# A change to a kernel

A Trainium2 kernel in Tile. Each change is traced through the code before it is run; then its result is given, and at the end why.

## The inputs

The reference program's inputs, by name, type and shape:

~~~text
x: float32 [3327, 256]
adj: float32 [3327, 3327]
L0_gnn_W: float32 [256, 256]
L0_gnn_b: float32 [256]
L1_gnn_W_proj: float32 [256, 256]
L1_gnn_b_proj: float32 [256]
L1_gnn_W_gcn: float32 [256, 256]
L1_gnn_b_gcn: float32 [256]
L2_gnn_W: float32 [256, 256]
L3_gnn_W1: float32 [64, 256]
L3_gnn_W2: float32 [64, 64]
L3_gnn_W3: float32 [64, 256]
L3_gnn_U1: float32 [2, 256, 256]
L3_gnn_U2: float32 [2, 256, 256]
L3_gnn_ln_g: float32 [256]
L3_gnn_ln_b: float32 [256]
~~~

## The kernel

This version passes the check below. Parts that the changes do not touch are left out, as marked.

~~~python
# ... lines 1 to 3 stand in the diff
from concourse import mybir
from concourse.masks import make_identity
from concourse._compat import with_exitstack
F32 = mybir.dt.float32
I32 = mybir.dt.int32
I16 = mybir.dt.int16
U8 = mybir.dt.uint8
BF16 = mybir.dt.bfloat16
AF = mybir.ActivationFunctionType
ALU = mybir.AluOpType
AX = mybir.AxisListType
PSUM = bass.MemoryType.PSUM
N = 3327
D = 256
DA = 64
P = 128
T = 26
NP = T * P
LAST = N - (T - 1) * P
NC = D // P
TOPK = 700
TOP_P = 0.9
# ... lines 26 to 31 stand in the diff
    tc: tile.TileContext,
    x: bass.AP,
    adj: bass.AP,
    adj_t: bass.AP,
    w0t: bass.AP,
    b0: bass.AP,
    wp: bass.AP,
    bp: bass.AP,
    wg: bass.AP,
    bg: bass.AP,
    w2t: bass.AP,
    a1t: bass.AP,
    a2t: bass.AP,
    a3t: bass.AP,
    u1t: bass.AP,
    u2t: bass.AP,
    ln_g: bass.AP,
    ln_b: bass.AP,
    out: bass.AP,
):
# ... lines 52 to 66 stand in the diff
    def transposed(src, pool, name, relu=False):
        pt = ps_tr.tile([P, 4, P], F32, tag="tr", name=f"pt_{name}")
        for c in range(NC):
            nc.tensor.transpose(pt[:, c, :], src[:, c * P : (c + 1) * P], ident)
        dst = pool.tile([P, NC, P], F32, tag="xT", name=f"xT_{name}")
        nc.scalar.activation(dst, pt[:, :NC, :], AF.Relu if relu else AF.Copy)
        return dst
    def search(es, t_bits, top_bit, measure, target, pool, name):
        n = len(es)
        for b in range(top_bit, -1, -1):
            cand = pool.tile([P, 2], I32, tag="cand", name=f"cand_{name}_{b}")
            nc.vector.tensor_scalar(cand[:, :n], t_bits[:, :n], 1 << b, None, ALU.bitwise_or)
            got = pool.tile([P, 2], F32, tag="got", name=f"got_{name}_{b}")
            for j, e in enumerate(es):
                measure(e, cand[:, j : j + 1].bitcast(F32), got[:, j : j + 1])
            reached = pool.tile([P, 2], I32, tag="reached", name=f"reached_{name}_{b}")
            nc.vector.tensor_tensor(reached[:, :n], got[:, :n], target[:, :n], ALU.is_ge)
            nc.vector.scalar_tensor_tensor(
                t_bits[:, :n], reached[:, :n], b, t_bits[:, :n],
                ALU.logical_shift_left, ALU.bitwise_or,
            )
    def keep_first(e, t, n_tied, eq, rank):
# ... lines 89 to 114 stand in the diff
        wpool = lctx.enter_context(tc.tile_pool(name="wpool", bufs=1))
        slabs = lctx.enter_context(tc.tile_pool(name="slabs", bufs=3))
        work = lctx.enter_context(tc.tile_pool(name="work", bufs=3))
        small = lctx.enter_context(tc.tile_pool(name="small", bufs=4))
        xs = xp.tile([P, T, D], F32, name="xs")
        nc.gpsimd.memset(xs[:, T - 1, :], 0.0)
        half = (T - 1) // 2
        for a, b in ((0, half), (half, T - 1)):
            nc.sync.dma_start(
                xs[:, a:b, :], x[a * P : b * P, :].rearrange("(t p) d -> p t d", p=P)
            )
        nc.sync.dma_start(xs[:LAST, T - 1, :], x[(T - 1) * P :, :])
        def weight(src, name):
            w = wpool.tile([P, NC, D], F32, name=name)
            nc.scalar.dma_start(w, src.rearrange("(c p) e -> p c e", p=P))
            return w
        def row(src, pool, name):
            r = pool.tile([P, D], F32, name=name)
            nc.scalar.dma_start(r, src.partition_broadcast(P))
            return r
        w0s, wps, wgs, w2s = (weight(w, n) for w, n in ((w0t, "w0s"), (wp, "wps"), (wg, "wgs"), (w2t, "w2s")))
        b0s, bps, bgs = (row(b, wpool, n) for b, n in ((b0, "b0s"), (bp, "bps"), (bg, "bgs")))
        counts = xp.tile([P, T], F32, name="counts")
        def load_slab(m, name):
            s = slabs.tile([P, T, P], F32, tag="slab", name=f"slab_{name}_{m}")
            nc.sync.dma_start(s, adj_t[m])
            return s
        def slab_times(s, rhs, width, name):
            acc = ps_acc.tile([P, 512], F32, tag="acc", name=f"acc_{name}")
            for k in range(T):
                nc.tensor.matmul(
                    acc[:, :width], s[:, k, :], rhs[:, k, :width], start=(k == 0), stop=(k == T - 1)
                )
            return acc
        mv = [xp.tile([P, T, 2], F32, name=f"mv{i}") for i in range(4)]
        rstd = [xp.tile([P, T], F32, name=f"rstd{i}") for i in range(4)]
        def row_stats(layer, m):
            st = small.tile([P, 6], F32, tag="st", name=f"st_{layer}_{m}")
            nc.vector.bn_stats(st, xs[:, m, :])
            nc.vector.bn_aggr(mv[layer][:, m, :], st)
        def finish_stats(layer):
            r = rstd[layer]
            nc.vector.tensor_scalar(r, mv[layer][:, :, 1], EPS, None, ALU.add)
            nc.scalar.activation(r, r, AF.Sqrt)
            nc.vector.reciprocal(r, r)
        def normalised(layer, m, dst):
            nc.vector.tensor_scalar(
                dst, xs[:, m, :], mv[layer][:, m, 0:1], rstd[layer][:, m : m + 1],
                ALU.subtract, ALU.mult,
            )
        def normed_T(layer, m):
            xn = work.tile([P, D], F32, tag="xn", name=f"xn_{layer}_{m}")
            normalised(layer, m, xn)
            return transposed(xn, work, f"{layer}_{m}", relu=True)
        def project(hT, w, name):
            acc = ps_acc.tile([P, 512], F32, tag="acc", name=f"prj_{name}")
            for c in range(NC):
                nc.tensor.matmul(acc[:, :D], hT[:, c, :], w[:, c, :], start=(c == 0), stop=(c == NC - 1))
            return acc[:, :D]
        for m in range(T):
            row_stats(0, m)
        finish_stats(0)
        rhs0 = xp.tile([P, T, D + 1], F32, tag="rhs", name="rhs0")
        nc.gpsimd.memset(rhs0[:, :, D : D + 1], 1.0)
        for m in range(T):
            pr = project(normed_T(0, m), w0s, f"0_{m}")
            nc.vector.tensor_tensor(rhs0[:, m, :D], pr, b0s, ALU.add)
        for m in range(T):
            s = load_slab(m, "0")
            acc = slab_times(s, rhs0, D + 1, f"l0_{m}")
            pos = work.tile([P, T, P], BF16, tag="pos", name=f"pos_{m}", bufs=2)
# ... lines 186 to 194 stand in the diff
        finish_stats(1)
        nc.vector.reciprocal(rinv, rs)
        nc.scalar.activation(dinv, rs, AF.Sqrt)
# ... lines 198 to 207 stand in the diff
        for m in range(T):
            pr = project(normed_T(1, m), wps, f"1_{m}")
            h2 = work.tile([P, D], F32, tag="h2", name=f"h2_{m}")
            nc.vector.tensor_tensor(h2, pr, bps, ALU.add)
            nc.scalar.activation(h2, h2, AF.Tanh)
            pr2 = project(transposed(h2, work, f"h2_{m}"), wgs, f"1g_{m}")
            nc.vector.tensor_copy(rhs1[:, m, :D], pr2)
        def finish1(m, acc):
            y = work.tile([P, D], F32, tag="y", name=f"y1_{m}")
            nc.vector.tensor_tensor(y, acc[:, :D], bgs, ALU.add)
            nc.vector.scalar_tensor_tensor(xs[:, m, :], y, 0.0, xs[:, m, :], ALU.max, ALU.add)
        def filtered(a):
            nc.vector.scalar_tensor_tensor(a, a, 0.0, a, ALU.max, ALU.mult)
            nc.scalar.activation(a, a, AF.Tanh)
        most_v = nc.values_load(flag[0:1, 0:1])
        with tc.If(most_v > TOPK) as cmp:
            with tc.tile_pool(name="tk", bufs=2) as tk, tc.tile_pool(name="tk1", bufs=1) as tk1:
                junk = tk1.tile([P, NP], U8, name="tk_junk")
                eq = tk1.tile([P, NP], U8, name="tk_eq")
                rank = tk1.tile([P, NP], I16, name="tk_rank")
                k_all = tk1.tile([P, 2], F32, name="k_all")
                nc.vector.memset(k_all, float(TOPK))
                def count(e, t, c):
                    nc.vector.tensor_scalar(junk, e, t, None, ALU.is_ge, ALU.add, accum_out=c)
                for m in range(T):
                    n = P if m < T - 1 else LAST
                    e = tk.tile([P, NP], F32, tag="tk_e", name=f"tk_e_{m}")
                    if n < P:
                        nc.gpsimd.memset(e, 0.0)
                    else:
                        nc.gpsimd.memset(e[:, N:], 0.0)
                    nc.sync.dma_start(e[:n, :N], adj[m * P : m * P + n, :])
                    filtered(e)
                    t_bits = tk.tile([P, 2], I32, tag="tk_t", name=f"tk_t_{m}")
                    nc.vector.memset(t_bits, 0)
                    search([e], t_bits, 29, count, k_all, small, f"tk_{m}")
                    t = t_bits[:, 0:1].bitcast(F32)
                    nc.vector.tensor_scalar(eq, e, t, None, ALU.is_equal)
                    above = small.tile([P, 1], F32, tag="above", name=f"tk_above_{m}")
                    nc.vector.tensor_scalar(junk, e, t, None, ALU.is_gt, ALU.add, accum_out=above)
                    nc.vector.scalar_tensor_tensor(e, e, t, e, ALU.is_gt, ALU.mult)
# ... lines 249 to 255 stand in the diff
                filtered(s.rearrange("p k m -> p (k m)"))
                finish1(m, slab_times(s, rhs1, D, f"l1_{m}"))
        for m in range(T):
            row_stats(2, m)
        finish_stats(2)
        rhs2 = xp.tile([P, T, D + 1], F32, tag="rhs", name="rhs2")
        for m in range(T):
            pr = project(normed_T(2, m), w2s, f"2_{m}")
            nc.vector.tensor_scalar(rhs2[:, m, :D], pr, dinv[:, m : m + 1], None, ALU.mult)
        for m in range(T):
            s = load_slab(m, "2")
            acc = slab_times(s, rhs2, D, f"l2_{m}")
            y = work.tile([P, D], F32, tag="y", name=f"y2_{m}")
            nc.vector.tensor_tensor(y, acc[:, :D], rhs2[:, m, :D], ALU.add)
            nc.vector.tensor_scalar(y, y, dinv[:, m : m + 1], 0.0, ALU.mult, ALU.max)
            nc.vector.tensor_tensor(xs[:, m, :], xs[:, m, :], y, ALU.add)
# ... lines 272 to 451 stand in the diff
    import concourse.tile as _tile
    from concourse import mybir as _mybir
    from concourse.bass_utils import run_bass_kernel_spmd as _run
    a = {k: _np.asarray(v) for k, v in inputs.items()}
    padded = _np.zeros((NP, NP), a["adj"].dtype)
    padded[:N, :N] = a["adj"]
    given = {
        "x": a["x"],
        "adj": a["adj"],
        "adj_t": padded.reshape(T, P, T, P).transpose(0, 3, 2, 1),
        "w0t": a["L0_gnn_W"].T,
        "b0": a["L0_gnn_b"],
        "wp": a["L1_gnn_W_proj"],
        "bp": a["L1_gnn_b_proj"],
        "wg": a["L1_gnn_W_gcn"],
        "bg": a["L1_gnn_b_gcn"],
        "w2t": a["L2_gnn_W"].T,
        "a1t": a["L3_gnn_W1"].T,
        "a2t": a["L3_gnn_W2"].T,
        "a3t": a["L3_gnn_W3"].T,
        "u1t": a["L3_gnn_U1"].transpose(0, 2, 1),
        "u2t": a["L3_gnn_U2"].transpose(0, 2, 1),
# ... lines 474 to 478 left out
    for name, v in given.items():
        v = _np.ascontiguousarray(v)
        arrays[f"in_{name}_dram"] = v
        args.append(
            nc.dram_tensor(f"in_{name}_dram", v.shape, _mybir.dt.from_np(v.dtype), kind="ExternalInput").ap()
        )
    args.append(nc.dram_tensor("out_0_dram", (N, D), _mybir.dt.float32, kind="ExternalOutput").ap())
# ... lines 486 to 489 left out
~~~

## The check

Each version is built for the chip and then run in the instruction-level simulator with its race detector on. The run must end, and the outputs must be finite and agree with the reference within bounds. A version can fail by a data race, a semaphore race, a deadlock, NaN or inf, wrong values, a read of memory that it has not written, or a refusal by the build. The simulator fills memory that was never written with NaN and refuses most reads of bytes that still belong to an earlier tile. Tile gives a tile its slot at its first write; tiles of one tag take their slots in the order in which the code first writes them, while other ready work may be reordered; a deadlock over slots is found when the kernel is built.

## Change 1, to the kernel above

~~~diff
--- before.py
+++ after.py
@@ -1,3 +1,4 @@
+import math
 from contextlib import ExitStack
 import concourse.bass as bass
 import concourse.tile as tile
@@ -26,6 +27,11 @@
 EPS = 1e-5
 LOW = 12
 HIGH = T - LOW
+Z90 = 1.2815516
+PDF90 = 0.1754983
+AIM = 20.0
+ROUNDS = 5
+ROUNDING = 4e-6
 @with_exitstack
 def kernel_body(
     ctx: ExitStack,
@@ -52,15 +58,17 @@
     nc = tc.nc
     const = ctx.enter_context(tc.tile_pool(name="const", bufs=1))
     ps_tr = ctx.enter_context(tc.tile_pool(name="ps_tr", bufs=2, space=PSUM))
-    ps_acc = ctx.enter_context(tc.tile_pool(name="ps_acc", bufs=3, space=PSUM))
-    ps_row = ctx.enter_context(tc.tile_pool(name="ps_row", bufs=3, space=PSUM))
+    ps_acc = ctx.enter_context(tc.tile_pool(name="ps_acc", bufs=2, space=PSUM))
+    ps_row = ctx.enter_context(tc.tile_pool(name="ps_row", bufs=2, space=PSUM))
     dram = ctx.enter_context(tc.tile_pool(name="dram", bufs=1, space=bass.MemoryType.DRAM))
     ident = const.tile([P, P], F32, name="ident")
     make_identity(nc, ident)
     ones = const.tile([P, 1], F32, name="ones")
     nc.gpsimd.memset(ones, 1.0)
     x3_dram = dram.tile([P, T, D], F32, name="x3_dram")
-    h3 = const.tile([P, T, D + 1], F32, name="h3")
+    z_dram = dram.tile([P, T, D], F32, name="z_dram")
+    hT_dram = dram.tile([P, T, NC, P], F32, name="hT_dram")
+    h3 = const.tile([P, T, D], F32, name="h3")
     rs = const.tile([P, T], F32, name="rs")
     rinv = const.tile([P, T], F32, name="rinv")
     dinv = const.tile([P, T], F32, name="dinv")
@@ -89,26 +97,31 @@
         nc.vector.tensor_tensor_scan(rank, eq, eq, 0.0, ALU.add, ALU.max)
         nc.vector.scalar_tensor_tensor(eq, rank, n_tied, eq, ALU.is_lt, ALU.mult)
         nc.vector.scalar_tensor_tensor(e, eq, t, e, ALU.mult, ALU.add)
-    def rows_times(e, rhs, width, pool, name):
-        acc = ps_acc.tile([P, 512], F32, tag="acc", name=f"acc_{name}")
-        groups = [range(g, min(g + 4, T)) for g in range(0, T, 4)]
+    GROUPS = [range(g, min(g + 4, T)) for g in range(0, T, 4)]
+    def rows_times_steps(acc, e, rhs, pool, name):
+        width = rhs.shape[2]
         def turn(g):
             pt = ps_tr.tile([P, 4, P], F32, tag="tr", name=f"pt_{name}_{g}")
-            blocks = groups[g]
+            blocks = GROUPS[g]
             for j, k in enumerate(blocks):
                 nc.tensor.transpose(pt[:, j, :], e[:, k * P : (k + 1) * P], ident)
-            eT = pool.tile([P, 4, P], F32, tag="eT", name=f"eT_{name}_{g}")
-            nc.scalar.copy(eT[:, : len(blocks), :], pt[:, : len(blocks), :])
+            eT = pool.tile([P, 4, P], F32, tag="eT", name=f"eT_{name}_{g}", bufs=3)
+            with tc.high_priority():
+                nc.scalar.copy(eT[:, : len(blocks), :], pt[:, : len(blocks), :])
             return eT
-        nxt = turn(0)
-        for g, blocks in enumerate(groups):
-            eT = nxt
-            if g + 1 < len(groups):
-                nxt = turn(g + 1)
+        ready = [turn(0), turn(1)]
+        for g, blocks in enumerate(GROUPS):
+            if g + 2 < len(GROUPS):
+                ready.append(turn(g + 2))
             for j, k in enumerate(blocks):
                 nc.tensor.matmul(
-                    acc[:, :width], eT[:, j, :], rhs[:, k, :width], start=(k == 0), stop=(k == T - 1)
+                    acc[:, :width], ready[g][:, j, :], rhs[:, k, :], start=(k == 0), stop=(k == T - 1)
                 )
+            yield g
+    def rows_times(e, rhs, pool, name):
+        acc = ps_acc.tile([P, 512], F32, tag="acc", name=f"acc_{name}")
+        for _ in rows_times_steps(acc, e, rhs, pool, name):
+            pass
         return acc
     with ExitStack() as lctx:
         xp = lctx.enter_context(tc.tile_pool(name="xp", bufs=1))
@@ -186,9 +199,9 @@
             nc.vector.tensor_scalar(pos, s, 0.0, None, ALU.is_gt)
             part = work.tile([P, P], F32, tag="part", name=f"part_{m}")
             nc.vector.tensor_reduce(part, pos.rearrange("p k m -> p m k"), AX.X, ALU.add)
-            pc = ps_row.tile([P, 512], F32, tag="row", name=f"pc_{m}")
-            nc.tensor.matmul(pc[:, :1], part, ones, start=True, stop=True)
-            nc.vector.tensor_copy(counts[:, m : m + 1], pc[:, :1])
+            pc = ps_row.tile([P, 2, 512], F32, tag="row", name=f"pc_{m}")
+            nc.tensor.matmul(pc[:, 0, :1], part, ones, start=True, stop=True)
+            nc.vector.tensor_copy(counts[:, m : m + 1], pc[:, 0, :1])
             nc.vector.tensor_tensor(xs[:, m, :], xs[:, m, :], acc[:, :D], ALU.add)
             nc.vector.tensor_scalar(rs[:, m : m + 1], acc[:, D : D + 1], 1.0, None, ALU.add)
             row_stats(1, m)
@@ -198,10 +211,10 @@
         nc.vector.reciprocal(dinv, dinv)
         most = small.tile([P, 1], F32, name="most")
         nc.vector.tensor_reduce(most, counts, AX.X, ALU.max)
-        pm = ps_row.tile([P, 512], F32, tag="row", name="pm")
-        nc.tensor.transpose(pm[:1, :P], most, ident)
+        pm = ps_row.tile([P, 2, 512], F32, tag="row", name="pm")
+        nc.tensor.transpose(pm[:1, 0, :P], most, ident)
         most1 = small.tile([1, 1], F32, name="most1")
-        nc.vector.tensor_reduce(most1, pm[:1, :P], AX.X, ALU.max)
+        nc.vector.tensor_reduce(most1, pm[:1, 0, :P], AX.X, ALU.max)
         flag = xp.tile([1, 1], I32, name="flag")
         nc.vector.tensor_copy(flag, most1)
         rhs1 = xp.tile([P, T, D + 1], F32, tag="rhs", name="rhs1")
@@ -249,7 +262,7 @@
                     tied = small.tile([P, 1], F32, tag="tied", name=f"tk_tied_{m}")
                     nc.vector.tensor_scalar(tied, above, -1.0, TOPK + 1.0, ALU.mult, ALU.add)
                     keep_first(e, t, tied, eq, rank)
-                    finish1(m, rows_times(e, rhs1, D, work, f"tk_{m}"))
+                    finish1(m, rows_times(e, rhs1[:, :, :D], work, f"tk_{m}"))
         with cmp.Else():
             for m in range(T):
                 s = load_slab(m, "1")
@@ -272,180 +285,457 @@
             nc.scalar.dma_start(x3_dram[:, m, :], xs[:, m, :])
             row_stats(3, m)
         finish_stats(3)
-        nc.gpsimd.memset(h3[:, :, D : D + 1], 1.0)
-        for m in range(T):
-            normalised(3, m, h3[:, m, :D])
-            nc.vector.tensor_scalar(h3[:, m, :D], h3[:, m, :D], 0.0, None, ALU.max)
+        for m in range(T):
+            normalised(3, m, h3[:, m, :])
+            nc.vector.tensor_scalar(h3[:, m, :], h3[:, m, :], 0.0, None, ALU.max)
+    def only_exp_and_ln():
+        tc.keep_in_program_order(nc.scalar.preload_act_table_set("natural_log_exp_and_others"))
+    only_exp_and_ln()
     big = ctx.enter_context(tc.tile_pool(name="big", bufs=1))
     keys = ctx.enter_context(tc.tile_pool(name="keys", bufs=2))
     ep = ctx.enter_context(tc.tile_pool(name="ep", bufs=3))
-    slabs3 = ctx.enter_context(tc.tile_pool(name="slabs3", bufs=2))
-    w3 = ctx.enter_context(tc.tile_pool(name="w3", bufs=3))
+    slabs3 = ctx.enter_context(tc.tile_pool(name="slabs3", bufs=3))
+    w3 = ctx.enter_context(tc.tile_pool(name="w3", bufs=2))
     sm3 = ctx.enter_context(tc.tile_pool(name="sm3", bufs=4))
-    xf1 = big.tile([P, T, D], F32, name="xf1")
-    xa1 = big.tile([P, T, D + 1], F32, name="xa1")
-    nc.gpsimd.memset(xa1[:, :, D : D + 1], 1.0)
-    junk = big.tile([P, NP], U8, name="junk")
-    eq = big.tile([P, NP], U8, name="eq")
-    rank = big.tile([P, NP], I16, name="rank")
-    a1s = big.tile([P, NC, DA], F32, name="a1s")
+    fs = big.tile([P, T, D], F32, name="fs")
+    vs = big.tile([P, T, D], F32, name="vs")
+    qT = big.tile([P, T * P], F32, name="qT")
+    QUARTERS = (0, 7, 14, 20, 26)
+    w = big.tile([P, 7 * P], F32, name="w")
+    junk = w.bitcast(U8)[:, :NP]
+    junk_a = big.tile([P, NP], U8, name="junk_a")
+    def column(value, name):
+        c = big.tile([P, 1], F32, name=name)
+        nc.gpsimd.memset(c, value)
+        return c
+    tiny = column(1e-5, "tiny")
+    ln_z = column(math.log(Z90), "ln_z")
+    eps3 = column(EPS, "eps3")
+    a1s = sm3.tile([P, NC, DA], F32, name="a1s", bufs=1)
     nc.scalar.dma_start(a1s, a1t.rearrange("(c p) e -> p c e", p=P))
-    a2s = big.tile([DA, 2, DA], F32, name="a2s")
+    a2s = sm3.tile([DA, DA], F32, name="a2s", bufs=1)
+    nc.scalar.dma_start(a2s, a2t)
     a3s = big.tile([P, NC, 2, DA], F32, name="a3s")
     for i in range(2):
-        nc.scalar.dma_start(a2s[:, i, :], a2t)
         nc.scalar.dma_start(a3s[:, :, i, :], a3t.rearrange("(c p) e -> p c e", p=P))
     u1s = big.tile([P, 2, NC, D], F32, name="u1s")
     nc.scalar.dma_start(u1s, u1t.rearrange("s (c p) e -> p s c e", p=P))
-    u2s = big.tile([P, 2, NC, D], F32, name="u2s")
-    nc.scalar.dma_start(u2s, u2t.rearrange("s (c p) e -> p s c e", p=P))
+    u2s = big.tile([P, NC, 2, D], F32, name="u2s")
+    for i in range(2):
+        nc.scalar.dma_start(u2s[:, :, i, :], u2t[i].rearrange("(c p) e -> p c e", p=P))
     gs = big.tile([P, D], F32, name="gs")
     nc.scalar.dma_start(gs, ln_g.partition_broadcast(P))
     bs = big.tile([P, D], F32, name="bs")
     nc.scalar.dma_start(bs, ln_b.partition_broadcast(P))
-    def add_keys(kT, xT, m):
-        pk = ps_acc.tile([P, 512], F32, tag="acc", name=f"pk_{kT.name}_{m}")
+    a12s = big.tile([P, NC, 2, DA], F32, name="a12s")
+    pw = ps_tr.tile([P, 4, P], F32, tag="tr", name="pt_w1")
+    for c in range(NC):
+        nc.tensor.transpose(pw[:DA, c, :], a1s[:, c, :], ident)
+    w1s = w3.tile([DA, NC, P], F32, tag="xT", name="w1s")
+    nc.scalar.copy(w1s, pw[:DA, :NC, :])
+    p12 = ps_acc.tile([P, 512], F32, tag="acc", name="p12")
+    for c in range(NC):
+        nc.tensor.matmul(p12[:, c * DA : (c + 1) * DA], w1s[:, c, :], a2s, start=True, stop=True)
+    for i in range(2):
+        nc.scalar.copy(a12s[:, :, i, :], p12[:, : NC * DA].rearrange("p (c e) -> p c e", c=NC))
+    halves = big.tile([P, P], F32, name="halves")
+    for i in range(2):
+        nc.vector.tensor_tensor(
+            halves[:, i * DA : (i + 1) * DA], ident[:, :DA], ident[:, DA:], ALU.add
+        )
+    ones_sq = big.tile([P, P], F32, name="ones_sq")
+    nc.gpsimd.memset(ones_sq, 1.0)
+    real = big.tile([P, 1], F32, name="real")
+    nc.vector.tensor_scalar(real, ident[:, LAST : LAST + 1], -1.0, 1.0, ALU.mult, ALU.add)
+    def add_node(kT, ksum, xT, m, name):
+        acc = ps_acc.tile([P, 512], F32, tag="acc", name=f"pkq_{name}")
+        for i, w12 in enumerate((a3s, a12s)):
+            for c in range(NC):
+                nc.tensor.matmul(
+                    acc[:, i * P : (i + 1) * P], w12[:, c].rearrange("p i e -> p (i e)"), xT[:, c, :],
+                    start=(c == 0), stop=(c == NC - 1),
+                )
+        r, col = (0, m) if m < LOW else (DA, m - LOW)
+        n = P if m < T - 1 else LAST
+        with tc.high_priority():
+            nc.scalar.activation(
+                kT[r : r + DA, col * P : col * P + n], acc[r : r + DA, :n], AF.Copy,
+                accum_out=ksum[r : r + DA, m : m + 1],
+            )
+            nc.scalar.copy(qT[:, m * P : (m + 1) * P], acc[:, P : 2 * P])
+    def new_keys(name):
+        kT = keys.tile([P, HIGH * P], F32, tag="kT", name=f"kT_{name}")
+        ksum = keys.tile([P, T], F32, tag="ksum", name=f"ksum_{name}")
+        nc.gpsimd.memset(ksum, 0.0)
+        return kT, ksum
+    def centre(kT, ksum, name):
+        total = sm3.tile([P, 1], F32, tag="ktotal", name=f"ktotal_{name}")
+        nc.vector.tensor_reduce(total, ksum, AX.X, ALU.add)
+        pk = ps_acc.tile([P, 512], F32, tag="acc", name=f"pk_mean_{name}")
+        nc.tensor.matmul(pk[:, :1], halves, total, start=True, stop=True)
+        mean = sm3.tile([P, 1], F32, tag="kmean", name=f"kmean_{name}")
+        nc.vector.tensor_scalar(mean, pk[:, :1], -1.0 / N, None, ALU.mult)
+        for r, n in ((0, LOW * P), (DA, N - LOW * P)):
+            k = kT[r : r + DA, :n]
+            nc.vector.tensor_scalar(k, k, mean[r : r + DA, :], None, ALU.add)
+    def query(xT, dst, name):
+        pq = ps_acc.tile([P, 512], F32, tag="acc", name=f"pq_{name}")
         for c in range(NC):
             nc.tensor.matmul(
-                pk[:, :P], a3s[:, c].rearrange("p i e -> p (i e)"), xT[:, c, :],
+                pq[:, :P], a12s[:, c].rearrange("p i e -> p (i e)"), xT[:, c, :],
                 start=(c == 0), stop=(c == NC - 1),
             )
-        r, col = (0, m) if m < LOW else (DA, m - LOW)
-        nc.scalar.copy(kT[r : r + DA, col * P : (col + 1) * P], pk[r : r + DA, :P])
-    def queries(xT, name):
-        p1 = ps_acc.tile([P, 512], F32, tag="acc", name=f"p1_{name}")
-        for c in range(NC):
-            nc.tensor.matmul(p1[:DA, :P], a1s[:, c, :], xT[:, c, :], start=(c == 0), stop=(c == NC - 1))
-        q1 = w3.tile([DA, P], F32, tag="q1", name=f"q1_{name}")
-        nc.scalar.copy(q1, p1[:DA, :P])
-        p2 = ps_acc.tile([P, 512], F32, tag="acc", name=f"p2_{name}")
-        nc.tensor.matmul(p2[:, :P], a2s.rearrange("p i e -> p (i e)"), q1, start=True, stop=True)
-        qT = w3.tile([P, P], F32, tag="qT", name=f"qT_{name}")
-        nc.scalar.copy(qT, p2[:, :P])
-        return qT
-    def scores(step, m, xa, kT, target):
+        nc.scalar.copy(dst, pq[:, :P])
+    CHUNKS = (NP - 256) // 1024
+    def logits_steps(kT, q, e, name, evict):
+        main = e[:, : CHUNKS * 1024].rearrange("p (h c n) -> p h c n", h=2, n=512)
+        for c in range(CHUNKS + 1):
+            pl = ps_row.tile([P, 2, 512], F32, tag="row", name=f"pl_{name}_{c}")
+            if c < CHUNKS:
+                for h in range(2):
+                    nc.tensor.matmul(
+                        pl[:, h, :], q[h * DA : (h + 1) * DA, :],
+                        kT[h * DA : (h + 1) * DA, c * 512 : (c + 1) * 512],
+                        start=True, stop=True,
+                    )
+                evict(c, main[:, :, c, :], pl)
+                yield c
+            else:
+                n = N - CHUNKS * 1024
+                nc.tensor.matmul(
+                    pl[:, 0, :n], q[DA:, :], kT[DA:, c * 512 : c * 512 + n], start=True, stop=True
+                )
+                evict(c, e[:, CHUNKS * 1024 : N], pl[:, 0, :n])
+                yield c
+    def scores(step, m, kT):
         name = f"{step}_{m}"
-        xT = transposed(xa[:, m, :], w3, f"q_{name}")
-        qT = queries(xT, name)
         e = ep.tile([P, NP], F32, tag="e", name=f"e_{name}")
         nc.gpsimd.memset(e[:, N:], 0.0)
-        for r, first, end in ((0, 0, LOW * P), (DA, LOW * P, N)):
-            for n0 in range(first, end, 512):
-                w = min(512, end - n0)
-                pl = ps_row.tile([P, 512], F32, tag="row", name=f"pl_{name}_{n0}")
+        parts = sm3.tile([P, CHUNKS + 1], F32, tag="parts", name=f"parts_{name}")
+        def evict(c, dst, src):
+            nc.scalar.activation(dst, src, AF.Exp, accum_out=parts[:, c : c + 1])
+        return e, parts, logits_steps(kT, qT[:, m * P : (m + 1) * P], e, name, evict)
+    def search_fast(step, m, e, parts, st):
+        name = f"{step}_{m}"
+        def s(tag, width=1):
+            bufs = (6 if tag == "den" else 2) if width < 32 else 1
+            return sm3.tile([P, width], F32, tag=tag, name=f"{tag}_{name}", bufs=bufs)
+        total, mean, lnv, c, t = s("total"), s("mean"), s("lnv"), s("c"), s("t")
+        nc.vector.tensor_reduce(total, parts, AX.X, ALU.add)
+        nc.scalar.activation(mean, total, AF.Ln, scale=1.0 / N)
+        nc.scalar.activation(lnv, mean, AF.Ln, bias=tiny, scale=2.0)
+        nc.scalar.activation(c, lnv, AF.Exp, bias=ln_z, scale=0.5)
+        nc.vector.scalar_tensor_tensor(t, mean, 2.0, c, ALU.mult, ALU.subtract)
+        nc.scalar.activation(t, t, AF.Exp)
+        target = st["target"][:, m : m + 1]
+        nc.vector.tensor_scalar(target, total, TOP_P, None, ALU.mult)
+        rest, rate = s("rest"), s("rate")
+        nc.vector.tensor_tensor(rest, total, target, ALU.subtract)
+        nc.vector.reciprocal(rate, total)
+        nc.vector.scalar_tensor_tensor(rate, rate, -1.0 / (PDF90 * Z90), c, ALU.mult, ALU.mult)
+        short, sign, u, t1 = s("short"), s("sign"), s("u0"), s("t1")
+        nc.scalar.activation(junk_a, e, AF.Relu, scale=-1.0, bias=t, accum_out=short)
+        nc.scalar.activation(junk_a, e, AF.Sign, scale=-1.0, bias=t, accum_out=sign)
+        nc.vector.tensor_scalar(u, sign, 0.5, NP / 2 - AIM, ALU.mult, ALU.add)
+        nc.vector.scalar_tensor_tensor(u, u, t, short, ALU.mult, ALU.subtract)
+        nc.vector.tensor_scalar(u, u, rest, t, ALU.subtract, ALU.mult)
+        nc.vector.scalar_tensor_tensor(t1, u, rate, t, ALU.mult, ALU.add)
+        t = t1
+        got, u, t2 = s("got"), s("u1"), s("t2")
+        nc.vector.scalar_tensor_tensor(junk, e, t, e, ALU.is_lt, ALU.mult, accum_out=got)
+        nc.vector.scalar_tensor_tensor(u, t, -AIM, got, ALU.mult, ALU.add)
+        nc.vector.tensor_scalar(u, u, rest, t, ALU.subtract, ALU.mult)
+        nc.vector.scalar_tensor_tensor(t2, u, rate, t, ALU.mult, ALU.add)
+        t = t2
+        below, first, cand = s("below", 4), s("first"), s("cand", 8 * T)
+        for g in range(4):
+            a, b = QUARTERS[g : g + 2]
+            eg = e[:, a * P : b * P]
+            nc.vector.scalar_tensor_tensor(
+                w[:, : (b - a) * P], eg, t, eg, ALU.is_lt, ALU.mult, accum_out=below[:, g : g + 1]
+            )
+            for k in range(a, b):
+                nc.vector.max(cand[:, 8 * k : 8 * k + 8], w[:, (k - a) * P : (k - a + 1) * P])
+        nc.vector.tensor_reduce(first, below, AX.X, ALU.add)
+        nc.vector.tensor_tensor(first, total, first, ALU.subtract)
+        v = s("v", 8 * ROUNDS)
+        for k in range(ROUNDS):
+            nc.vector.max(v[:, 8 * k : 8 * k + 8], cand)
+            if k + 1 < ROUNDS:
+                left = s(f"cand{k % 2}", 8 * T)
+                nc.vector.match_replace(left, v[:, 8 * k : 8 * k + 8], cand, 0.0)
+                cand = left
+        cum, out = s("cum", 8 * ROUNDS), s("out", 8 * ROUNDS)
+        nc.vector.tensor_tensor_scan(cum, v, v, first, ALU.add, ALU.max)
+        nc.vector.scalar_tensor_tensor(out, cum, target, v, ALU.subtract, ALU.is_ge)
+        nc.vector.scalar_tensor_tensor(out, out, t, v, ALU.mult, ALU.max)
+        least = st["least"][:, m : m + 1]
+        nc.vector.tensor_reduce(least, out, AX.X, ALU.min)
+        nc.vector.scalar_tensor_tensor(
+            e, e, least, e, ALU.is_ge, ALU.mult, accum_out=st["kept"][:, m : m + 1]
+        )
+        den = s("den")
+        nc.vector.reciprocal(den, st["kept"][:, m : m + 1])
+        return den
+    def new_state(step):
+        return {
+            k: sm3.tile([P, T], F32, tag=f"all_{k}", name=f"all_{k}_{step}", bufs=1)
+            for k in ("target", "least", "kept")
+        }
+    def failed(step, st):
+        ok, x = (
+            sm3.tile([P, T], F32, tag=f"{t}_all", name=f"{t}_{step}", bufs=1) for t in ("ok", "x")
+        )
+        nc.vector.scalar_tensor_tensor(
+            ok, st["target"], 1.0 - ROUNDING, st["kept"], ALU.mult, ALU.is_le
+        )
+        nc.vector.tensor_tensor(x, st["kept"], st["least"], ALU.subtract)
+        nc.vector.scalar_tensor_tensor(x, st["target"], 1.0 + ROUNDING, x, ALU.mult, ALU.is_gt)
+        nc.vector.tensor_tensor(ok, ok, x, ALU.mult)
+        nc.vector.tensor_scalar(ok, ok, -1.0, 1.0, ALU.mult, ALU.add)
+        nc.vector.tensor_tensor(ok[:, T - 1 :], ok[:, T - 1 :], real, ALU.mult)
+        pf = ps_acc.tile([P, 512], F32, tag="acc", name=f"pf_{step}")
+        nc.tensor.matmul(pf[:, :T], ones_sq, ok, start=True, stop=True)
+        flags = sm3.tile([1, T + 1], I32, tag="flags", name=f"flags_{step}", bufs=1)
+        nc.vector.tensor_copy(flags[:, :T], pf[:1, :T])
+        most3 = sm3.tile([1, 1], F32, tag="most3", name=f"most3_{step}")
+        nc.vector.tensor_reduce(most3, pf[:1, :T], AX.X, ALU.max)
+        nc.vector.tensor_copy(flags[:, T:], most3)
+        return flags
+    def propagated_steps(acc, step, m, xf):
+        h = T // 2
+        for g in range(2):
+            s = slabs3.tile([P, h, P], F32, tag="slab3", name=f"slab3_{step}_{m}_{g}")
+            nc.sync.dma_start(s, adj_t[m, :, g * h : (g + 1) * h, :])
+            if m // h == g:
+                nc.gpsimd.tensor_tensor(s[:, m - g * h, :], s[:, m - g * h, :], ident, ALU.add)
+            for j in range(h):
+                k = g * h + j
+                nc.tensor.matmul(acc[:, :D], s[:, j, :], xf[:, k, :], start=(k == 0), stop=(k == T - 1))
+                yield k
+    def new_acc(name):
+        return ps_acc.tile([P, 512], F32, tag="acc", name=name)
+    def run(steps, at=None):
+        for k in steps:
+            for what in (at or {}).get(k, ()):
+                what()
+    class AttentionOfFirstStep:
+        def __init__(self, m, acc, den, name):
+            self.m, self.name = m, name
+            self.xa = w3.tile([P, D], F32, tag="xa", name=f"xa_{name}")
+            with tc.high_priority():
+                nc.scalar.activation(self.xa, acc[:, :D], AF.Copy, scale=den)
+        def turn(self):
+            with tc.high_priority():
+                self.xT = transposed(self.xa, w3, f"a_{self.name}")
+        def node(self):
+            add_node(kT1, ksum1, self.xT, self.m, f"1_{self.name}")
+        def values(self):
+            m = self.m
+            acc = new_acc(f"u2_{self.name}")
+            for c in range(NC):
                 nc.tensor.matmul(
-                    pl[:, :w], qT[r : r + DA, :], kT[r : r + DA, n0 - first : n0 - first + w],
-                    start=True, stop=True,
+                    acc, self.xT[:, c, :], u2s[:, c].rearrange("p s e -> p (s e)"),
+                    start=(c == 0), stop=(c == NC - 1),
                 )
-                nc.scalar.copy(e[:, n0 : n0 + w], pl[:, :w])
-        top = sm3.tile([P, 1], F32, tag="top", name=f"top_{name}")
+            z = w3.tile([P, D], F32, tag="z", name=f"z0_{self.name}")
+            with tc.high_priority():
+                nc.scalar.copy(vs[:, m, :], acc[:, D:])
+                nc.vector.tensor_tensor(z, acc[:, :D], h3[:, m, :], ALU.add)
+            nc.sync.dma_start(z_dram[:, m, :], z)
+    class PropagationOfFirstStep:
+        def __init__(self, m, acc):
+            self.m = m
+            self.xf = w3.tile([P, D], F32, tag="xf", name=f"xf_{m}")
+            with tc.high_priority():
+                nc.scalar.activation(self.xf, acc[:, :D], AF.Copy, scale=rinv[:, m : m + 1])
+            self.hT = w3.tile([P, NC, P], F32, tag="hT", name=f"hT_{m}")
+            nc.sync.dma_start(self.hT, hT_dram[:, m])
+        def turn(self):
+            with tc.high_priority():
+                self.xT = transposed(self.xf, w3, f"f_{self.m}")
+        def sums(self):
+            acc = new_acc(f"u1_{self.m}")
+            parts = [(xT[:, c, :], u1s[:, s, c, :]) for s, xT in enumerate((self.hT, self.xT)) for c in range(NC)]
+            for i, (xT, u) in enumerate(parts):
+                nc.tensor.matmul(acc[:, :D], xT, u, start=(i == 0), stop=(i == len(parts) - 1))
+            with tc.high_priority():
+                nc.scalar.copy(fs[:, self.m, :], acc[:, :D])
+    def finish3(m, y, acc, name):
+        z = w3.tile([P, D], F32, tag="z", name=f"z1_{name}")
+        nc.sync.dma_start(z, z_dram[:, m, :])
+        x3 = w3.tile([P, D], F32, tag="xf", name=f"x3_{name}")
+        nc.sync.dma_start(x3, x3_dram[:, m, :])
+        nc.gpsimd.tensor_tensor(z, z, y, ALU.add)
+        with tc.high_priority():
+            nc.vector.scalar_tensor_tensor(z, acc[:, :D], rinv[:, m : m + 1], z, ALU.mult, ALU.add)
+        st = sm3.tile([P, 6], F32, tag="st3", name=f"st3_{name}")
+        nc.vector.bn_stats(st, z)
+        mv3 = sm3.tile([P, 2], F32, tag="mv3", name=f"mv3_{name}")
+        nc.vector.bn_aggr(mv3, st)
+        r, y = (sm3.tile([P, 1], F32, tag=t, name=f"{t}_{name}") for t in ("r3", "rr3"))
+        nc.scalar.activation(r, mv3[:, 1:2], AF.Ln, bias=eps3)
+        nc.scalar.activation(r, r, AF.Exp, scale=-0.5)
+        nc.vector.tensor_scalar(y, mv3[:, 1:2], EPS, r, ALU.add, ALU.mult)
+        nc.vector.scalar_tensor_tensor(y, y, -0.5, r, ALU.mult, ALU.mult)
+        nc.vector.scalar_tensor_tensor(r, y, 1.5, r, ALU.add, ALU.mult)
+        nc.vector.tensor_scalar(z, z, mv3[:, 0:1], r, ALU.subtract, ALU.mult)
+        nc.gpsimd.tensor_tensor(z, z, gs, ALU.mult)
+        nc.gpsimd.tensor_tensor(z, z, bs, ALU.add)
+        nc.gpsimd.tensor_tensor(z, z, x3, ALU.add)
+        n = P if m < T - 1 else LAST
+        nc.sync.dma_start(out[m * P : m * P + n, :], z[:n, :])
+    def attention_of_second_step(m, acc, den, name):
+        y = w3.tile([P, D], F32, tag="xa", name=f"y_{name}")
+        with tc.high_priority():
+            nc.scalar.activation(y, acc[:, :D], AF.Copy, scale=den)
+        return y
+    def mass(e, t, s):
+        nc.vector.scalar_tensor_tensor(junk, e, t, e, ALU.is_ge, ALU.mult, accum_out=s)
+    def general(step, m, kT, gen):
+        name = f"g_{step}_{m}"
+        if step == 0:
+            q = w3.tile([P, NC, P], F32, tag="xT", name=f"q_{name}")[:, 0, :]
+            query(transposed(h3[:, m, :], w3, f"q_{name}"), q, name)
+        else:
+            q = qT[:, m * P : (m + 1) * P]
+        e = ep.tile([P, NP], F32, tag="e", name=f"e_{name}")
+        nc.gpsimd.memset(e[:, N:], 0.0)
+        run(logits_steps(kT, q, e, name, lambda c, dst, src: nc.scalar.copy(dst, src)))
+        def s(tag, width=1, dtype=F32):
+            return gen.tile([P, width], dtype, tag=tag, name=f"{tag}_{name}")
+        top, total, target = s("top"), s("gtotal"), s("gtarget", 2)
         nc.vector.tensor_reduce(top, e[:, :N], AX.X, ALU.max)
         nc.vector.tensor_scalar(top, top, -1.0, 0.5, ALU.mult, ALU.add)
-        total = sm3.tile([P, 1], F32, tag="total", name=f"total_{name}")
         nc.scalar.activation(e[:, :N], e[:, :N], AF.Exp, bias=top, accum_out=total)
-        nc.vector.tensor_scalar(target, total, TOP_P, None, ALU.mult)
-        return e, xT
-    def mass(e, t, s):
-        nc.vector.scalar_tensor_tensor(junk, e, t, e, ALU.is_ge, ALU.mult, accum_out=s)
-    def nucleus(e, t, target, name):
-        above = sm3.tile([P, 1], F32, tag="above3", name=f"above_{name}")
-        tied = sm3.tile([P, 1], F32, tag="tied3", name=f"tied_{name}")
+        nc.vector.tensor_scalar(target[:, 0:1], total, TOP_P, None, ALU.mult)
+        t_bits = s("t_bits", 2, I32)
+        nc.vector.memset(t_bits, 0x38000000)
+        search([e], t_bits, 26, mass, target, gen, name)
+        t = t_bits[:, 0:1].bitcast(F32)
+        above, tied = s("above3"), s("tied3")
+        rank, eq = (
+            slabs3.tile([P, T // 2, P], F32, tag="slab3", name=f"{t}_{name}").rearrange("p k m -> p (k m)")
+            for t in ("rank", "eq")
+        )
+        rank, eq = rank.bitcast(I16), eq.bitcast(U8)[:, :NP]
         nc.vector.tensor_scalar(eq, e, t, None, ALU.is_equal)
         nc.vector.scalar_tensor_tensor(e, e, t, e, ALU.is_gt, ALU.mult, accum_out=above)
         nc.vector.reciprocal(tied, t)
-        nc.vector.tensor_tensor(above, target, above, ALU.subtract)
+        nc.vector.tensor_tensor(above, target[:, 0:1], above, ALU.subtract)
         nc.vector.tensor_tensor(tied, above, tied, ALU.mult)
         nc.vector.tensor_scalar(tied, tied, 0.5, 1.0, ALU.max, ALU.add)
         keep_first(e, t, tied, eq, rank)
-    def propagated(step, m, xf):
-        acc = ps_acc.tile([P, 512], F32, tag="acc", name=f"xf_{step}_{m}")
-        nc.tensor.matmul(acc[:, :D], ident, xf[:, m, :D], start=True, stop=False)
-        for g in range(2):
-            h = T // 2
-            s = slabs3.tile([P, h, P], F32, tag="slab3", name=f"slab3_{step}_{m}_{g}")
-            nc.sync.dma_start(s, adj_t[m, :, g * h : (g + 1) * h, :])
-            for j in range(h):
-                k = g * h + j
-                nc.tensor.matmul(acc[:, :D], s[:, j, :], xf[:, k, :D], start=False, stop=(k == T - 1))
-        return acc
-    def finish3(m, xaT1, xf2, xa2):
-        parts = [
-            (xaT1, u2s[:, 0]),
-            (transposed(xf1[:, m, :], w3, f"f1_{m}"), u1s[:, 0]),
-            (transposed(xf2, w3, f"f2_{m}"), u1s[:, 1]),
-            (transposed(xa2, w3, f"a2_{m}"), u2s[:, 1]),
-        ]
-        acc = ps_acc.tile([P, 512], F32, tag="acc", name=f"z_{m}")
-        nc.tensor.matmul(acc[:, :D], ident, h3[:, m, :D], start=True, stop=False)
-        for i, (xT, u) in enumerate(parts):
-            for c in range(NC):
-                nc.tensor.matmul(
-                    acc[:, :D], xT[:, c, :], u[:, c, :], start=False, stop=(i == 3 and c == NC - 1)
-                )
-        x3 = w3.tile([P, D], F32, tag="x3", name=f"x3_{m}")
-        nc.sync.dma_start(x3, x3_dram[:, m, :])
-        st = sm3.tile([P, 6], F32, tag="st3", name=f"st3_{m}")
-        nc.vector.bn_stats(st, acc[:, :D])
-        mv3 = sm3.tile([P, 2], F32, tag="mv3", name=f"mv3_{m}")
-        nc.vector.bn_aggr(mv3, st)
-        sd = sm3.tile([P, 1], F32, tag="sd", name=f"sd_{m}")
-        nc.vector.tensor_scalar(sd, mv3[:, 1:2], EPS, None, ALU.add)
-        nc.scalar.activation(sd, sd, AF.Sqrt)
-        nc.vector.reciprocal(sd, sd)
-        y = w3.tile([P, D], F32, tag="y3", name=f"y3_{m}")
-        nc.vector.tensor_scalar(y, acc[:, :D], mv3[:, 0:1], sd, ALU.subtract, ALU.mult)
-        nc.gpsimd.tensor_tensor(y, y, gs, ALU.mult)
-        nc.gpsimd.tensor_tensor(y, y, bs, ALU.add)
-        nc.gpsimd.tensor_tensor(y, y, x3, ALU.add)
-        n = P if m < T - 1 else LAST
-        nc.sync.dma_start(out[m * P : m * P + n, :], y[:n, :])
-    kT = keys.tile([P, HIGH * P], F32, tag="kT", name="kT_0")
-    for m in range(T):
-        add_keys(kT, transposed(h3[:, m, :], w3, f"k_0_{m}"), m)
-    def scores_for(step, m, xa, kT, targets):
-        p, j = divmod(m, 2)
-        if j == 0:
-            targets[p] = sm3.tile([P, 2], F32, tag="target", name=f"target_{step}_{p}")
-        return scores(step, m, xa, kT, targets[p][:, j : j + 1])
-    for step in range(2):
-        xf, xa = (h3, h3) if step == 0 else (xf1, xa1)
-        if step == 0:
-            kT_next = keys.tile([P, HIGH * P], F32, tag="kT", name="kT_1")
-        targets = {}
-        made = {m: scores_for(step, m, xa, kT, targets) for m in range(2)}
-        for p in range(T // 2):
-            pair = (2 * p, 2 * p + 1)
-            t_bits = sm3.tile([P, 2], I32, tag="t_bits", name=f"t_{step}_{p}")
-            nc.vector.memset(t_bits, 0x38000000)
-            search([made[m][0] for m in pair], t_bits, 26, mass, targets[p], sm3, f"{step}_{p}")
-            new_f = {}
-            for m in pair:
-                acc = propagated(step, m, xf)
-                new_f[m] = xf1[:, m, :] if step == 0 else w3.tile(
-                    [P, D], F32, tag="xf2", name=f"xf2_{m}"
-                )
-                nc.scalar.activation(new_f[m], acc[:, :D], AF.Copy, scale=rinv[:, m : m + 1])
-            for j, m in enumerate(pair):
-                if m + 2 < T:
-                    ahead = m + 2
-                    if j == 0:
-                        made[ahead] = scores_for(step, ahead, xa, kT, targets)
-                e, xT = made.pop(m)
-                nucleus(e, t_bits[:, j : j + 1].bitcast(F32), targets[p][:, j : j + 1], f"{step}_{m}")
-                acc = rows_times(e, xa, D + 1, w3, f"a_{step}_{m}")
-                if j == 1 and m + 2 < T:
-                    made[ahead] = scores_for(step, ahead, xa, kT, targets)
-                den = sm3.tile([P, 1], F32, tag="den", name=f"den_{step}_{m}")
-                nc.vector.reciprocal(den, acc[:, D : D + 1])
-                if step == 0:
-                    nc.scalar.activation(xa1[:, m, :D], acc[:, :D], AF.Copy, scale=den)
-                    add_keys(kT_next, transposed(xa1[:, m, :], w3, f"k_1_{m}"), m)
-                else:
-                    xa2 = w3.tile([P, D], F32, tag="xa2", name=f"xa2_{m}")
-                    nc.scalar.activation(xa2, acc[:, :D], AF.Copy, scale=den)
-                    finish3(m, xT, new_f[m], xa2)
-        if step == 0:
-            kT = kT_next
+        kept, den = s("gkept"), s("gden")
+        nc.scalar.activation(junk_a, e, AF.Copy, accum_out=kept)
+        nc.vector.reciprocal(den, kept)
+        return e, den
+    def if_failed(step, flags, body):
+        n_failed = nc.values_load(flags[0:1, T : T + 1])
+        with tc.If(n_failed > 0):
+            with tc.tile_pool(name=f"gen{step}", bufs=1) as gen:
+                for m in range(T):
+                    n_here = nc.values_load(flags[0:1, m : m + 1])
+                    with tc.If(n_here > 0):
+                        body(m, gen)
+    kT0, ksum0 = new_keys("0")
+    kT1, ksum1 = new_keys("1")
+    AHEAD = 3
+    LATE = 3
+    in_order = {mybir.EngineType.PE}
+    with tc.manual_schedule(engines=in_order):
+        turned = {}
+        def turn_h(m):
+            turned[m] = transposed(h3[:, m, :], w3, f"k_0_{m}")
+            nc.sync.dma_start(hT_dram[:, m], turned[m])
+        turn_h(0)
+        for m in range(T):
+            if m + 1 < T:
+                turn_h(m + 1)
+            add_node(kT0, ksum0, turned.pop(m), m, f"0_{m}")
+        centre(kT0, ksum0, "0")
+        st0, made, dens, props = new_state("0"), {}, {}, []
+        def prepare(step, m, kT):
+            made[m] = scores(step, m, kT)
+            return made[m][2]
+        def find(step, m, st):
+            dens[m] = search_fast(step, m, *made[m][:2], st)
+        def propagate_first(m, at):
+            acc = new_acc(f"f0_{m}")
+            run(propagated_steps(acc, 0, m, h3), at)
+            props.append(PropagationOfFirstStep(m, acc))
+        def spread(steps, first=3, gap=5):
+            return {first + gap * i: [lambda: next(steps, None)] for i in range(CHUNKS + 1)}
+        def merged(*plans):
+            out = {}
+            for p in plans:
+                for k, v in p.items():
+                    out.setdefault(k, []).extend(v)
+            return out
+        run(prepare(0, 0, kT0))
+        find(0, 0, st0)
+        for m in range(2):
+            propagate_first(m, spread(prepare(0, m + 1, kT0)))
+            find(0, m + 1, st0)
+        for m in range(T):
+            acc = new_acc(f"a0_{m}")
+            plan = {}
+            if props:
+                p = props.pop(0)
+                plan = {2: [p.turn], 4: [p.sums]}
+            run(rows_times_steps(acc, made.pop(m)[0], h3, w3, f"a0_{m}"), plan)
+            a = AttentionOfFirstStep(m, acc, dens.pop(m), f"{m}")
+            after = {11: [a.turn], 17: [a.node], 24: [a.values]}
+            steps = prepare(0, m + AHEAD, kT0) if m + AHEAD < T else iter(())
+            if m + 2 < T - LATE:
+                propagate_first(m + 2, merged(spread(steps), after))
+            else:
+                run(steps)
+                for k in after:
+                    after[k][0]()
+            if m + AHEAD < T:
+                find(0, m + AHEAD, st0)
+        flags0 = failed("0", st0)
+        propagate_first(T - LATE, {})
+    def redo_first(m, gen):
+        e, den = general(0, m, kT0, gen)
+        a = AttentionOfFirstStep(m, rows_times(e, h3, w3, f"ga0_{m}"), den, f"g{m}")
+        a.turn()
+        a.node()
+        a.values()
+    if_failed(0, flags0, redo_first)
+    only_exp_and_ln()
+    with tc.manual_schedule(engines=in_order):
+        centre(kT1, ksum1, "1")
+        st1 = new_state("1")
+        run(prepare(1, 0, kT1))
+        find(1, 0, st1)
+        for i in range(1, LATE):
+            plan = spread(prepare(1, i, kT1))
+            p = props.pop(0)
+            propagate_first(T - LATE + i, merged(plan, {2: [p.turn], 10: [p.sums]}))
+            find(1, i, st1)
+        p = props.pop(0)
+        p.turn()
+        p.sums()
+        def propagate_second(m, at):
+            acc = new_acc(f"f1_{m}")
+            run(propagated_steps(acc, 1, m, fs), at)
+            return acc
+        for m in range(T):
+            acc = new_acc(f"a1_{m}")
+            run(rows_times_steps(acc, made.pop(m)[0], vs, w3, f"a1_{m}"))
+            y = attention_of_second_step(m, acc, dens.pop(m), f"{m}")
+            plan = spread(prepare(1, m + AHEAD, kT1)) if m + AHEAD < T else {}
+            finish3(m, y, propagate_second(m, plan), f"{m}")
+            if m + AHEAD < T:
+                find(1, m + AHEAD, st1)
+        flags1 = failed("1", st1)
+    def redo_second(m, gen):
+        e, den = general(1, m, kT1, gen)
+        y = attention_of_second_step(m, rows_times(e, vs, w3, f"ga1_{m}"), den, f"g{m}")
+        finish3(m, y, propagate_second(m, {}), f"g{m}")
+    if_failed(1, flags1, redo_second)
 def kernel(**inputs):
     import numpy as _np
     import concourse.bacc as _bacc
~~~

### Trace

1. Hunks in order.
- Imports and constants.
- `ps_acc` and `ps_row` drop to 2 bufs; new `z_dram`, `hT_dram`; `h3` loses its ones column.
- `rows_times` becomes a generator with two groups of lookahead; `eT` has bufs=3.
- `pc`, `pm` become `[P,2,512]`, written at index 0.
- The top-k call passes `rhs1[:, :, :D]`.
- Layer 3 is rewritten: `fs`, `vs`, `qT`, `w`/`junk`, `a12s`, centred keys, `search_fast`, `failed`, nested `If` fallbacks, TensorE in program order.

2. PSUM banks: `tr` 2×1, `acc` 2×1, `row` 2×2, total 8 of 8.

3. SBUF bytes per partition in layer 3, tiles padded to 32.
- const: 512+32+26624+3×128 = 27552.
- big: 2×26624+13312+3584+3328+1024+8192+2048+1024+512+512+4×32 = 86912.
- keys: 2×(7168+128) = 14592. ep: 3×13312 = 39936. slabs3: 3×6656 = 19968.
- w3: `eT` 6144, plus `xT`, `xa`, `z`, `xf`, `hT` at 2048 each = 16384.
- sm3: `a1s`, `a2s` 768; three `cand` tags 2496; `v`, `cum`, `out` 480; state 384; `ok`, `x` 256; `flags` 128; `parts` 128; seven 4-buf tags 896; sixteen 2-buf tags 1024; `den` 192; together 6752.
- gen: 11×32 = 352.
- Sum 212448. The Trainium skill, "SBUF — State Buffer", gives about 208 KiB usable, 212992. It fits by a few hundred bytes.

4. Do two row tiles share a bank? In `logits_steps`, h=0 (rows 0–63) writes `pl[:, 0, :]` and h=1 (rows 64–127) writes `pl[:, 1, :]`, separate banks. The tail chunk writes bank 0 of a new tile, whose slot was released only after the earlier `evict`. In `values`, ScalarE reads `acc[:, D:]` and VectorE `acc[:, :D]` in one bank of one tile, a pair that Tile serialises.

5. Does a second `start=True` damage an open group? In `add_node` group i=0 ends at c=1 before group i=1 starts. The Trainium skill, "PSUM — Partial Sum Buffer", states that the flag clears bits and leaves data, so the keys survive. `p12` holds two single matmuls. `sums`, `node` and `values` interleave with an open accumulation, each on its own `acc` tile.

6. Is an unwritten key column read? For m=25, `col`=13 and n=127, so `kT[64:]` is written up to column 1791. `centre` reads `N - LOW*P` = 1791 columns. CHUNKS = 3072//1024 = 3. `main` maps h=0 to e columns 0–1535 and h=1 to 1536–3071. The tail has n=255, reads `kT[DA:, 1536:1791]` and writes e 3072–3326. Column 3327 comes from `memset(e[:, N:])`. The unused halves of `ksum` come from its memset. `spread` fires at k=3, 8, 13, 18, four calls for four chunks, so all of `parts` is written.

7. Is `qT` overwritten too early? `a.node` for m writes block m during trip m, while step-0 logits for block m were issued three trips earlier or in the prologue. The step-0 fallback rebuilds its query through `query(...)`. `centre(kT1, ...)` follows `if_failed(0, ...)`, so redone keys and sums are included.

8. `acc` slots with TensorE in order. Trip m: `a0_m` takes one slot. `u1_m` at g=4 takes the slot of the last propagation, freed by the copy in the `PropagationOfFirstStep` constructor. `f0_{m+2}` takes the slot of `u1_m`. `pkq` (k=17) needs `a0_m`, freed by the scaled copy with `den` m, already computed. `u2` (k=24) needs `pkq`, freed by its copies. In step 1, `a1_m` and `f1_m` alternate, and `f1_m` is freed in `finish3` by work that needs no later matmul.

9. Other slots.
- `eT`: turn(g+2) needs the slot of g−1, whose matmuls precede it on TensorE.
- `e`: blocks 0–2 fill three slots; `prepare(m+3)` follows the transposes of e_m.
- `props`: 0 and 1 in the prologue, m+2 up to 22, then 23 after `failed`, 24 and 25 in step 1. At most two `xf` and two `hT` tiles are live. p23 holds one of each across the first `If`, whose body uses neither tag.
- `cand0` and `cand1` alternate, so no `match_replace` reads the slot it writes.
- `general`: q and its source take both `xT` slots; `rank` and `eq` take two of three `slab3` slots.
No cycle appears.

10. Views. `w` is 3584 bytes, at least 3328 for `junk`. The widest quarter is 7 blocks, 896 columns. `rank` is 1664 fp32, 3328 I16. `fs` blocks 0–25 are all written before `propagate_second`; `hT_dram` and `z_dram` are pool tiles written before their loads.

11. Algebra. `p12[d,e]` sums `a1t[d,j]·a2t[j,e]`, the old two-stage query. `halves` adds partitions p and p+64, and subtracting the mean key shifts each logit row by a constant. With `fs = h3·U1[0] + xf1·U1[1]`, `rinv·(A+I)·fs` equals `xf1·U1[0] + xf2·U1[1]`. `vs = xa1·U2[1]`, so y is `xa2·U2[1]`; z0 is `xa1·U2[0] + h3`. The identity is added at slab index `m - g*h`, block k=m. The Newton step gives r·(1.5 − 0.5·(var+eps)·r²).

12. NaN risk. Centred logits have row mean 0, so `mean` = ln(total/N) ≥ 0 up to rounding, and `tiny` keeps `2·mean+1e-5` positive. For a padded row with q=0: e=1, c≈0.004, t goes 0.996, 0.998, 0.9998; `v` is 0, `least`=t, `kept`=total, so `den` is finite. `real` zeroes partition 127 of the last flag column. Exp runs without a maximum subtracted; overflow needs a centred logit near 88, and the weight scale is not printed.

13. Selection. `cum` starts from the mass at or above t; an entry counts while `cum − target < v`, otherwise it is lifted to t, and the minimum is `least`. `failed` demands `kept ≥ target` and `kept − least < target` within 4e-6. Missed candidates or ties break one test and send the block to the exact search, which rewrites `vs`, `z_dram`, keys, or `out`.

14. Operands. Each VectorE op has at most one PSUM tensor input; GpSimd touches only SBUF tiles. `mean[r:r+DA]` starts on the partition of `k`. On U8 outputs of `Sign` and `Relu` the Trainium skill does not say; its page on activation tables states that the accumulator adds the fp32 results, so the sums are unaffected by the output dtype.

15. Weighing. No fault follows from the printed lines. The nearest dangers are a build refusal over the margin of a few hundred bytes or a new builder call, then values at the nucleus boundary. The riskiest new access is the tail read `kT[DA:, c*512 : c*512+n]`, closed by `n = N - CHUNKS * 1024`, which stops at the last written column. The version is expected to pass.

Verdict before the run: it passes the check (chance of passing: 62 in 100).

### Result

The version passed the check.

## Why change 1 passed

A near version deadlocked:

~~~text
DeadlockException: Deadlock detected!
Tile q_g_0_0_19222 (needed by I-19210, BassTileConditionalBlock from kernel.py::633) is waiting for a slot of tag 'hT' of pool 'w3' (bufs=2); only 1 of that tag's slots is held (by hT_23_19200), but this control-flow block can't start until as many are free as its body uses.
If the tiles on a line above must be live at the same time, raise bufs= for their tag or give some of them another tag.
  line 774, in kernel: with _tile.TileContext(nc) as tc:
~~~

From that version to this one:

~~~diff
--- before.py
+++ after.py
@@ -311,4 +311,5 @@
     tiny = column(1e-5, "tiny")
     ln_z = column(math.log(Z90), "ln_z")
+    eps3 = column(EPS, "eps3")
     a1s = sm3.tile([P, NC, DA], F32, name="a1s", bufs=1)
     nc.scalar.dma_start(a1s, a1t.rearrange("(c p) e -> p c e", p=P))
@@ -574,5 +575,6 @@
         nc.vector.bn_aggr(mv3, st)
         r, y = (sm3.tile([P, 1], F32, tag=t, name=f"{t}_{name}") for t in ("r3", "rr3"))
-        nc.vector.tensor_scalar(r, mv3[:, 1:2], EPS, -0.5, ALU.add, ALU.pow)
+        nc.scalar.activation(r, mv3[:, 1:2], AF.Ln, bias=eps3)
+        nc.scalar.activation(r, r, AF.Exp, scale=-0.5)
         nc.vector.tensor_scalar(y, mv3[:, 1:2], EPS, r, ALU.add, ALU.mult)
         nc.vector.scalar_tensor_tensor(y, y, -0.5, r, ALU.mult, ALU.mult)
@@ -594,5 +596,5 @@
         name = f"g_{step}_{m}"
         if step == 0:
-            q = w3.tile([P, NC, P], F32, tag="hT", name=f"q_{name}")[:, 0, :]
+            q = w3.tile([P, NC, P], F32, tag="xT", name=f"q_{name}")[:, 0, :]
             query(transposed(h3[:, m, :], w3, f"q_{name}"), q, name)
         else:
~~~

The tightest place is the first fallback `If`. `propagate_first(T - LATE, {})` runs just before `if_failed(0, flags0, redo_first)` and builds `PropagationOfFirstStep(23, acc)`. Its `hT` and `xf` tiles are read by `p.turn` and `p.sums` only in the second scheduled block, so each holds one of the two slots of its tag in `w3` across the `If`.

The deciding rule comes from the message: a control-flow block cannot start until as many slots of a tag are free as its body uses, not counting slots that tiles used in the body already hold. In the near version, `general` took `q` from `tag="hT"`. The message names `q_g_0_0_19222` waiting on tag 'hT' with one slot held by `hT_23_19200`. One slot was still free, so the body counted as using both, likely because it creates a `q` tile for each of the 26 blocks.

The passing line is `q = w3.tile([P, NC, P], F32, tag="xT", name=f"q_{name}")[:, 0, :]`. No `xT` tile is live at the `If`: the last ones are read by `a.node` and `a.values` of block 25, and p23 is turned only afterwards. The body creates an `xT` tile for `q` and one for the result of `transposed`, so it counts as using both slots, and both are free. The `xa`, `z`, `e`, `eT`, `slab3` and `acc` tiles are also all released before the block. The result comes from the build and the simulator; a chip run was not run.

The trace in hindsight. The forecast was right. Step 9 decided it: it noted that p23 holds one `xf` and one `hT` slot across the first `If`, whose body uses neither tag, and that `q` and its source take both `xT` slots. It did not state the rule on which slots the block needs free at entry. The result settles the space margin of step 3 (212448 bytes recounted, against an approximate limit), the builder calls left open in step 14, and, for these inputs, that no Exp overflow of step 12 reached the outputs. Step 12 rested on an unprinted weight scale. Whether any block took a fallback is not shown.

To carry over. When work is pipelined across a `tc.If`, list the tiles written before the block and read after it, and check that the body allocates from none of their tags unless `bufs` covers both the held tiles and the body's use.
